# A change to a kernel

A Trainium2 kernel in raw Bass. Each change is traced through the code before it is run; then its result is given, and at the end why.

## The inputs

From the reference program:

~~~python
kernel_name = 'mk_conv_seq_d2_conv_nhwc64_f43b41'
~~~

The reference program's inputs, by name, type and shape:

~~~text
x: float32 [8, 64, 64, 64]
L0_conv_wf: float32 [64, 8]
L0_conv_bf: float32 [8]
L0_conv_wg: float32 [64, 8]
L0_conv_bg: float32 [8]
L0_conv_wh: float32 [64, 64]
L0_conv_bh: float32 [64]
L0_conv_gamma: float32 []
L1_conv_Wq: float32 [64, 64]
L1_conv_bq: float32 [64]
L1_conv_Wk: float32 [64, 64]
L1_conv_bk: float32 [64]
L1_conv_Wv: float32 [64, 64]
L1_conv_bv: float32 [64]
L1_conv_gamma: float32 [1]
~~~

## The kernel

This version passes the check below. Parts that the changes do not touch are left out, as marked.

~~~python
from contextlib import ExitStack
import concourse.bass as bass
from concourse import mybir
F32 = mybir.dt.float32
F16 = mybir.dt.float16
BF16 = mybir.dt.bfloat16
I32 = mybir.dt.int32
ALU = mybir.AluOpType
ACT = mybir.ActivationFunctionType
AX_X = mybir.AxisListType.X
ds = bass.ds
P = 128
BANK = 512
EXPONENT_BITS = 0x7F800000
HALF_TOP = 14
def attention_pair_kernel(nc, x, wf, bf, wg, bg, wh, bh, gamma0, wq, bq, wk, bk, wv, bv, gamma1, out):
    B, H, W, C = x.shape
    N = H * W
    CK = wf.shape[1]
    T = N // P
    C1 = C + 1
    NQ = N // BANK
    CH = 2 * BANK
    NCH = N // CH
    BPC = CH // P
    KS = 4 * CK
    KM = KS + 2
    HIGH = 2 * KS
    KX = HIGH + KS + 1
    UP = 12
    MAX_UP = 15
    GFW = 2 * CK
    PW = GFW + C
    TR = BANK // P
    RND = T // TR
    RT = T // BPC
    ATN = N // BANK
    ATS = T * ATN
    U0 = 8
    U1 = 2 * NCH
    LAG0 = 5
    LAG1 = 7
    STEPS0, STEPS1 = NCH * T, T * NCH
    FREE_ST, FREE_A, FREE_E0, FREE_S1, FREE_E1 = 2, 4, U0, 2, U1
    FREE = 1
    EARLY = U0 // 4
    LAST = T - U0
    MROW_AT = LAST + 2
    TURN_AT = LAG0 + 1
    SUMS = 4
    SQ = CH // SUMS
    GROUP = 4
    ADDS = T // GROUP * (GROUP - 1) - 1
    TILES = BPC * ATN
    assert BPC == EARLY * (T // U0) and B % 2 == 0
# ... lines 56 to 58 left out
    with ExitStack() as ctx:
        def sb(name, shape, dt):
            return ctx.enter_context(nc.sbuf_tensor(name, shape, dt))
        def sem(name):
            return ctx.enter_context(nc.semaphore(name))
        score_banks = ctx.enter_context(nc.psum_tensor("score_banks", [P, 4, BANK], F32))
        sum_banks = ctx.enter_context(nc.psum_tensor("sum_banks", [P, 4, BANK], F32))
# ... lines 66 to 68 left out
        w0 = sb("w0", [C1, PW], F32)
# ... lines 70 to 75 left out
        gammas = sb("gammas", [P, 2], F32)
        ident = sb("ident", [P, P], F32)
        ident_h = sb("ident_h", [P, P], F16)
# ... lines 79 to 95 left out
        c_stack = sb("c_stack", [P, 2, BPC, KM], F16)
        g_tr = sb("g_tr", [P, 2, N], F16)
        f_tr = sb("f_tr", [P, 2, N], F16)
        tile_max = sb("tile_max", [P, BPC, ATN], F32)
        row_max0 = sb("row_max0", [P, BPC], F32)
        max_rest = sb("max_rest", [P, BPC], F32)
        inv_sum0 = sb("inv_sum0", [P, BPC], F32)
        inv_gam0 = sb("inv_gam0", [P, BPC], F32)
        v_sb = sb("v_sb", [P, BANK], F32)
        e_sum = sb("e_sum", [P, 2, CH], F32)
        d_sb = sb("d_sb", [P, SQ], F32)
        att0 = sb("att0", [P, BPC, C], F32)
        e_whole = sb("e_whole", [P, U1, CH], F32)
        o_tr = sb("o_tr", [P, NCH, BANK], F32)
# ... lines 110 to 141 left out
        a_ready, a_used = sem("a_ready"), sem("a_used")
        max_split, mrow_ps, mrow_sb = sem("max_split"), sem("mrow_ps"), sem("mrow_sb")
        st_ready, exp0_done, pv0_done = sem("st_ready"), sem("exp0_done"), sem("pv0_done")
        att0_ready, x_mid_ready = sem("att0_ready"), sem("x_mid_ready")
        bound_sent, bound_ps, w1s_ready = sem("bound_sent"), sem("bound_ps"), sem("w1s_ready")
        v1_ps, v1_sb = sem("v1_ps"), sem("v1_sb")
        qk_ps, high_done, low_done = sem("qk_ps"), sem("high_done"), sem("low_done")
        k_copied = [sem(f"k_copied_{j}") for j in range(NCH)]
        s_ready, bias_ready, exp1_done, pv1_done = sem("s_ready"), sem("bias_ready"), sem("exp1_done"), sem("pv1_done")
        below_ready, chunk_w_ready, y_ready = sem("below_ready"), sem("chunk_w_ready"), sem("y_ready")
        dve_step = sem("dve_step")
        v0_copied, d0_copied, turned0 = sem("v0_copied"), sem("d0_copied"), sem("turned0")
        e_added = sem("e_added")
        v_scaled_ready = sem("v_scaled_ready")
        o_act, o_dve, o_ps = sem("o_act"), sem("o_dve"), sem("o_ps")
        block = ctx.enter_context(nc.Block())
        N_W = 14
        def wait_x_tr(eng, image, layer, r=RT - 1):
            eng.wait_ge(xt_act[layer], image * RT + r + 1)
            eng.wait_ge(xt_dve[layer], image * RT + r + 1)
        def loads(image, early=False):
            return image + 1 if early else image * 2
        g_cols = g_tr[:, :, :].rearrange("k a n -> k (a n)")
        def on_pool(i):
            return i % GROUP != GROUP - 1
        def adds_with(i):
            return max((GROUP - 1) * (i // GROUP) + i % GROUP, 1)
        def half_of_blocks(r, odd):
            return x_tr[0:C, r * CH:(r + 1) * CH].rearrange("c (k a n) -> c k a n", a=2, n=P)[:, :, odd, :]
        def half_of_chunk(slot, odd):
            return e_whole[:, slot, :].rearrange("p (k a n) -> p k a n", a=2, n=P)[:, :, odd, :]
        @block.sync
        def _(sp):
            def load(image, first_block):
                sp.dma_start(x_in[:, first_block:first_block + T, :], x_t[image]).then_inc(x_loaded, 16)
            for col, w_, b_ in ((0, wg, bg), (CK, wf, bf), (GFW, wh, bh)):
                n = w_.shape[1]
                sp.dma_start(w0[0:C, col:col + n], w_).then_inc(w_in, 16)
                sp.dma_start(w0[C:C1, col:col + n], b_.unsqueeze(0)).then_inc(w_in, 16)
            load(0, 0)
            for k, w_, b_ in ((0, wq, bq), (1, wk, bk)):
                sp.dma_start(w1[0:C, k, :], w_).then_inc(w_in, 16)
                sp.dma_start(w1[C:C1, k, :], b_.unsqueeze(0)).then_inc(w_in, 16)
            sp.dma_start(w1v[0:C, :], wv).then_inc(w_in, 16)
            sp.dma_start(w1v[C:C1, :], bv.unsqueeze(0)).then_inc(w_in, 16)
            sp.dma_start(gammas[:, 0:1], gamma0.partition_broadcast(P)).then_inc(w_in, 16)
            sp.dma_start(gammas[:, 1:2], gamma1.partition_broadcast(P)).then_inc(w_in, 16)
            sp.wait_ge(xt_ps[0], RT)
            load(1 % B, 0)
            sp.wait_ge(xt_ps[0], 2 * RT)
            load(0, BPC)
            with sp.Fori(0, B) as image:
                ahead, following = (image + 2) % B, (image + 1) % B
                sp.wait_ge(x_mid_ready, image * NCH + NCH - 1 + FREE)
                load(ahead, 0)
                sp.wait_ge(xt_ps[1], (image + 1) * RT)
                load(following, BPC)
                for j in range(NCH):
                    cols = slice(j * CH, (j + 1) * CH)
                    for part, done in ((k_high, high_done), (k_low, low_done)):
                        sp.wait_ge(done, 2 * (image * NQ + (j + 1) * (CH // BANK)))
                        sp.dma_start(part[0:C, cols], part[C:P, cols]).then_inc(k_copied[j], 16)
                for j in range(NCH):
                    sp.wait_ge(y_ready, image * NCH + j + 1 + FREE)
                    sp.dma_start(out_t[image, :, j * BPC:(j + 1) * BPC, :],
                                 x_mid[:, j * BPC:(j + 1) * BPC, :]).then_inc(y_stored, 16)
            sp.wait_ge(x_loaded, (3 + 2 * B) * 16)
            sp.wait_ge(y_stored, 16 * (NCH * B + FREE))
        @block.gpsimd
        def _(pool):
            nc.gpsimd.memset(ident[:], 0.0).then_inc(ident_zero, 1)
            pool.wait_ge(ident_zero, 1)
            nc.gpsimd.affine_select(out=ident[:], in_=ident[:], compare_op=ALU.not_equal, fill=1.0, base=0,
# ... lines 215 to 235 left out
            def stack_g(image):
                pool.wait_ge(fg_abs_ready, image + 1)
                pool.sem_inc(pool_go, 1)
                nc.gpsimd.partition_all_reduce(fg_top[:, :], fg_abs[:, :], P,
                                               bass.bass_isa.ReduceOp.max).then_inc(fg_top_ready, 1)
                for half, (part, ready) in enumerate(((fg_high, high_ready), (fg_low, low_ready))):
                    pool.wait_ge(ready, image + 1)
                    src = part[:, :, 0, :].unsqueeze(2).to_broadcast([P, T, 2, CK])
                    one = ones_h[:, :].unsqueeze(2).unsqueeze(3).to_broadcast([P, T, 2, CK])
                    for col in (0, HIGH):
                        dst = g_stack[:, :, col:col + KS].rearrange("p t (r a c) -> p t r a c", r=2, a=2)[:, :, :, half, :]
                        nc.gpsimd.tensor_tensor(dst, src, one, ALU.mult).then_inc(g_stacked, 1)
            def add_probs(image, q, i):
                step = image * NCH * T + q * T + i
                acc = e_sum[:, q % 2, :]
                if i == 0:
                    return
                pool.wait_ge(exp0_done, step + 1 + FREE_ST)
                if i == 1:
                    pool.wait_ge(pv0_done, (image * NCH + max(q - 1, 0)) * T + FREE_E0)
                    nc.gpsimd.tensor_tensor(acc, e_whole[:, 0, :], e_whole[:, 1, :], ALU.add).then_inc(e_added, 1)
                    return
                pool.wait_ge(e_added, (image * NCH + q) * ADDS + adds_with(i) - 1)
                nc.gpsimd.tensor_tensor(acc, acc, e_whole[:, i % U0, :], ALU.add).then_inc(e_added, 1)
            def residual(image, q):
                pool.wait_ge(x_loaded, 16 * (2 * image + 3))
                pool.wait_ge(y_stored, (image * NCH + FREE) * 16)
                pool.wait_ge(att0_ready, image * NCH + q + 1 + FREE)
                nc.gpsimd.tensor_tensor(x_mid[:, q * BPC:(q + 1) * BPC, :], att0[:, :, :],
                                        x_in[:, (q + 1) * BPC:(q + 2) * BPC, :], ALU.add).then_inc(x_mid_ready, 1)
# ... lines 266 to 278 left out
        def _(pe):
            def transposes(image, layer, src):
                for r in range(RT):
                    if layer == 1:
                        pe.wait_ge(x_mid_ready, image * NCH + r + 1 + FREE)
                        pe.wait_ge(pj_act if r % 2 == 0 else pj_dve, (image + 2) * (RND // 2) + (RND - 4 + r) // 2 + 1)
                    for k in range(BPC // 2):
                        t = r * BPC + 2 * k
                        mm = nc.tensor.transpose(score_banks[:, r, k * P:(k + 1) * P],
                                                 src[:, t:t + 2, :].rearrange("p a c -> p (a c)"), ident[:, :])
                    mm.then_inc(xt_ps[layer], 1)
            def project0(image, par, early):
                pe.wait_ge(x_loaded, 16 * loads(image, early))
                transposes(image, 0, x_in)
                for r in range(RND):
                    if r < RT:
                        wait_x_tr(pe, image, 0, r)
                    if r >= 4:
                        pe.wait_ge(pj_act if r % 2 == 0 else pj_dve, image * (RND // 2) + (r - 4) // 2 + 1)
                    for k in range(TR):
                        t = r * TR + k
                        mm = nc.tensor.matmul(score_banks[:, r % 4, k * P:k * P + PW], x_tr[:, t * P:(t + 1) * P],
                                              w0[:, :], start=True, stop=True)
                    mm.then_inc(pj_ps, 1)
            def transpose_stacks(image, rounds=range(NCH)):
                for r in rounds:
                    for src, stacked, used, ready, which in ((f_stack, f_stacked, ft_sb, ft_ps, 0),
                                                             (g_stack, g_stacked, gt_sb, gt_ps, 1)):
                        if r == 0:
                            pe.wait_ge(stacked, (image + 1) * 4)
                        if r >= 2:
                            pe.wait_ge(used, image * NCH + r - 1)
                        bank = sum_banks[:, 2 * (r % 2) + which, :].bitcast(F16)
                        for k in range(BPC):
                            mm = nc.tensor.transpose(bank[:, k * P:(k + 1) * P], src[:, r * BPC + k, :], ident_h[:, :])
                        mm.then_inc(ready, 1)
            def max_pass_tiles(ahead, blk, js, banks=2):
                image, par, q = ahead
                for j in js:
                    pe.wait_ge(a_used, image * ATS + q * TILES + blk * ATN + j + 1 + FREE_A - banks)
                    nc.tensor.matmul(sum_banks[:, (2 + j % banks) % 4, :],
                                     g_tr[HIGH:KX, par, q * CH + blk * P:q * CH + (blk + 1) * P],
                                     f_tr[HIGH:KX, par, j * BANK:(j + 1) * BANK], start=True, stop=True).then_inc(a_ready, 1)
            def max_rows(ahead, tiles_ahead):
                image, par, q = ahead
                pe.wait_ge(a_used, image * ATS + (q + 1) * TILES + tiles_ahead + FREE_A)
                pe.wait_ge(max_split, image * NCH + q + 1)
                for k in range(BPC):
                    mm = nc.tensor.matmul(sum_banks[0:KM, 2 + k // 4, (k % 4) * P:(k % 4 + 1) * P],
                                          c_stack[:, q % 2, k, :], ident_h[:, :], start=True, stop=True)
                mm.then_inc(mrow_ps, 1)
            def scores0(image, par, q, i, ahead=None, blk=None, js=()):
                pe.wait_ge(exp0_done, image * NCH * T + q * T + i + 1)
                for h in range(2):
                    mm = nc.tensor.matmul(score_banks[:, 2 * (i % 2) + h, :], f_tr[0:KM, par, i * P:(i + 1) * P],
                                          g_tr[0:KM, par, q * CH + h * BANK:q * CH + (h + 1) * BANK],
                                          start=True, stop=True)
                    if h == 1:
                        mm.then_inc(st_ready, 1)
                    if js:
                        max_pass_tiles(ahead, blk, js[h:h + 1])
            def open_sums(banks):
                for j in range(banks):
                    nc.tensor.matmul(sum_banks[:, j, :], zeros[:, :],
                                     zeros[:, :].unsqueeze(1).to_broadcast([P, BANK // P, P]), start=True, stop=True,
                                     skip_group_check=True)
            def values0(image, par, q, i):
                pe.wait_ge(exp0_done, image * NCH * T + q * T + i + 1 + FREE_ST)
                if i == 0:
                    pe.wait_ge(att0_ready, image * NCH + q + FREE)
                first, final = i == 0, i == T - 1
                for half in range(2):
                    mm = nc.tensor.matmul(sum_banks[half * C:(half + 1) * C, 0, :], proj[:, par, i, GFW:PW],
                                          e_whole[:, i % U0, half * BANK:(half + 1) * BANK], start=first, stop=final,
                                          skip_group_check=True)
                    if half == 1 and on_pool(i):
                        mm.then_inc(pv0_done, 1)
                if not on_pool(i):
                    mm = sum_of(e_whole[:, i % U0, :], i == GROUP - 1, False)
                    if not final:
                        mm.then_inc(pv0_done, 1)
                if final:
                    pe.wait_ge(e_added, (image * NCH + q + 1) * ADDS)
                    sum_of(e_sum[:, q % 2, :], False, True).then_inc(pv0_done, 1)
            def sum_of(terms, first, final):
                for c in range(SUMS):
                    rows = slice(c * (P // SUMS), (c + 1) * (P // SUMS))
                    mm = nc.tensor.matmul(sum_banks[rows, 1, 0:SQ], ones_w[:, :], terms[:, c * SQ:(c + 1) * SQ],
                                          start=first, stop=final, skip_group_check=True)
                return mm
            def turn0(image, q):
                pe.wait_ge(v0_copied, image * NCH + q + 1)
                for k in range(BANK // P):
                    nc.tensor.transpose(sum_banks[:, 0, k * P:(k + 1) * P], v_sb[:, k * P:(k + 1) * P], ident[:, :])
                pe.wait_ge(d0_copied, image * NCH + q + 1)
                for k in range(SQ // P):
                    mm = nc.tensor.transpose(sum_banks[:, 1, k * P:(k + 1) * P], d_sb[:, k * P:(k + 1) * P], ident[:, :])
                mm.then_inc(turned0, 1)
            def after(image, par, q):
                return (image, par, q) if q < NCH else (image + 1, 1 - par, q - NCH)
            def chunk0(image, par, q):
                if q == 0:
                    pe.wait_ge(exp1_done, image * STEPS1 + FREE_S1)
                pe.wait_ge(mrow_sb, image * NCH + q + 1)
                for i in range(T):
                    tiles = range(2 * (i % 4), 2 * (i % 4) + 2)
                    if q == 0 and i == 0:
                        pe.wait_ge(y_ready, image * NCH + FREE)
                    if i < LAST:
                        scores0(image, par, q, i, after(image, par, q + 1), EARLY + i // 4, tiles)
                    elif i != MROW_AT + 1:
                        scores0(image, par, q, i, after(image, par, q + 2), (i - LAST) // 4, tiles)
                    else:
                        scores0(image, par, q, i)
                    if q > 0 and i < LAG0:
                        values0(image, par, q - 1, T - LAG0 + i)
                    elif q > 0 and i == TURN_AT:
                        turn0(image, q - 1)
                    elif q > 0 and i in (TURN_AT + 1, TURN_AT + 2):
                        for k in range(2):
                            values0(image, par, q, 2 * (i - TURN_AT - 1) + k)
                    elif i >= LAG0 and (q == 0 or i > TURN_AT):
                        values0(image, par, q, i - LAG0)
                    if i == MROW_AT:
                        max_rows(after(image, par, q + 1), 2 * (MROW_AT - LAST + 1))
                    elif i == MROW_AT + 1:
                        pe.wait_ge(mrow_sb, image * NCH + q + 2)
                        max_pass_tiles(after(image, par, q + 2), (i - LAST) // 4, tiles)
            def scores1(image, i, k, u):
                pe.wait_ge(exp1_done, image * STEPS1 + k + 1)
                for h in range(2):
                    col = (u % NCH) * CH + h * BANK
                    bank = score_banks[:, 2 * (u % 2) + h, :]
                    nc.tensor.matmul(bank, q_split[:, ds(i * P, P)], k_high[:, col:col + BANK], start=True, stop=False)
                    mm = nc.tensor.matmul(bank, q_split[:, ds(i * P, P)], k_low[:, col:col + BANK],
                                          start=False, stop=True)
                mm.then_inc(s_ready, 1)
            def values1(image, t, u):
                t, u = t + u // U1, u % U1
                i, j = t * 2 + u // NCH, u % NCH
                if j == 0:
                    pe.wait_ge(v_scaled_ready, image * T + i + 1)
                pe.wait_ge(exp1_done, image * STEPS1 + t * U1 + u + 1 + FREE_S1)
                for half in range(2):
                    mm = nc.tensor.matmul(sum_banks[half * C:(half + 1) * C, j, :].rearrange("c (k n) -> c k n", n=P),
                                          v_scaled[:, u // NCH, j, :], half_of_chunk(u, half),
                                          start=False, stop=True, skip_group_check=True)
                mm.then_inc(pv1_done, 1)
            def turn_back(image):
                for j in range(NCH):
                    pe.wait_ge(o_act if j % 2 == 0 else o_dve, image * (NCH // 2) + j // 2 + 1)
                    for k in range(BANK // P):
                        mm = nc.tensor.transpose(sum_banks[:, j, k * P:(k + 1) * P], o_tr[:, j, k * P:(k + 1) * P],
                                                 ident[:, :])
                    mm.then_inc(o_ps, 1)
            pe.wait_ge(ident_ready, 1)
            pe.wait_ge(const_ready, 10)
            pe.wait_ge(w_in, 16 * N_W)
            for image in range(2):
                project0(image, image, True)
                pe.wait_ge(pj_act, (image + 1) * (RND // 2))
                pe.wait_ge(pj_dve, (image + 1) * (RND // 2))
                transpose_stacks(image)
                pe.wait_ge(ft_sb, (image + 1) * NCH)
                pe.wait_ge(gt_sb, (image + 1) * NCH)
            for chunk, blocks in ((0, BPC), (1, EARLY)):
                for blk in range(blocks):
                    max_pass_tiles((0, 0, chunk), blk, range(ATN), 4)
            max_rows((0, 0, 0), EARLY * ATN)
            def image_steps(image, par):
                for q in range(NCH):
                    chunk0(image, par, q)
                for i in range(T - LAG0, T):
                    values0(image, par, NCH - 1, i)
                turn0(image, NCH - 1)
                pe.wait_ge(exp0_done, (image + 1) * NCH * T + FREE_ST)
                project0(image + 2, par, False)
                transposes(image, 1, x_mid)
                for r in range(NCH):
                    wait_x_tr(pe, image, 1, r)
                    for k in range(BPC):
                        t = r * BPC + k
                        mm = nc.tensor.matmul(score_banks[:, r, k * C:(k + 1) * C], x_tr[:, t * P:(t + 1) * P],
                                              w1v[:, :], start=True, stop=True)
                    mm.then_inc(v1_ps, 1)
                    if r == NCH - 2:
                        pe.wait_ge(bound_sent, image + 1)
                        nc.tensor.matmul(sum_banks[:, 0, 0:1], bound_in[:, :].to_broadcast([C1, P]), ones[:, :],
                                         start=True, stop=True).then_inc(bound_ps, 1)
                pe.wait_ge(w1s_ready, image + 1)
                pe.wait_ge(mrow_sb, (image + 1) * NCH + 1)
                pe.wait_ge(att0_ready, (image + 1) * NCH + FREE)
                pe.wait_ge(a_used, ((image + 1) * NCH + 1) * TILES + EARLY * ATN + FREE_A)
                for c in range(NQ):
                    if c < 4:
                        pe.wait_ge(v1_sb, image * NCH + c + 1)
                    else:
                        pe.wait_ge(low_done, 2 * (image * NQ + c - 3))
                    nc.tensor.matmul(score_banks[:, c % 4, :], w1s[:, :], x_tr[:, c * BANK:(c + 1) * BANK],
                                     start=True, stop=True).then_inc(qk_ps, 1)
                def steps1(t, first):
                    for u in range(U1):
                        if first and u < 2:
                            pe.wait_ge(low_done, 2 * ((image + 1) * NQ - 2 + 2 * u))
                        if first and u < NCH:
                            pe.wait_ge(k_copied[u], 32 * (image + 1))
                        scores1(image, t * 2 + u // NCH, t * U1 + u, u)
                        if first and 0 < u <= NCH:
                            transpose_stacks(image + 2, [u - 1])
                        if first and u == LAG1:
                            pe.wait_ge(ft_sb, (image + 3) * NCH)
                            pe.wait_ge(gt_sb, (image + 3) * NCH)
                            open_sums(NCH)
                        if not first or u >= LAG1:
                            values1(image, t, u - LAG1)
                steps1(0, True)
                with pe.Fori(1, T // 2) as t:
                    steps1(t, False)
                for u in range(U1 - LAG1, U1):
                    values1(image, T // 2 - 1, u)
                turn_back(image)
# ... lines 500 to 503 left out
        def _(act):
            def transposed(image, layer):
                for r in range(RT):
                    act.wait_ge(xt_ps[layer], image * RT + r + 1)
                    nc.scalar.copy(half_of_blocks(r, 0), score_banks[0:C, r, :].rearrange("c (k n) -> c k n", n=P)
                                   ).then_inc(xt_act[layer], 1)
            def max_rows(chunk, place):
                act.wait_ge(mrow_ps, chunk + 1)
                nc.scalar.copy(g_cols[KS:KM, place * CH:(place + 1) * CH].rearrange("p (a n) -> p a n", a=2),
                               sum_banks[KS:KM, 2:4, :]).then_inc(mrow_sb, 1)
            def copy_values0(image, q):
                act.wait_ge(pv0_done, (image * NCH + q + 1) * T + FREE_E0)
                nc.scalar.copy(v_sb[:, :], sum_banks[:, 0, :]).then_inc(v0_copied, 1)
            def chunk0(image, par, q):
                for i in range(T):
                    step = image * NCH * T + q * T + i
                    act.wait_ge(st_ready, step + 1)
                    act.wait_ge(pv0_done, step + 1)
                    if on_pool(i) and i >= U0:
                        act.wait_ge(e_added, (image * NCH + q) * ADDS + adds_with(i - U0))
                    elif on_pool(i) and q > 0:
                        act.wait_ge(e_added, (image * NCH + q - 1) * ADDS + adds_with(T + i - U0))
                    nc.scalar.activation(e_whole[:, i % U0, :].rearrange("p (a n) -> p a n", a=2),
                                         score_banks[:, 2 * (i % 2):2 * (i % 2) + 2, :],
                                         ACT.Exp, bias=no_bias[:, 0:1], scale=down0[:, par:par + 1]
                                         ).then_inc(exp0_done, 1)
                    if q > 0 and i == LAG0:
                        copy_values0(image, q - 1)
                    if i == MROW_AT:
                        max_rows(image * NCH + q + 1, (par * NCH + q + 1) % (2 * NCH))
            def project0(image, par):
                transposed(image, 0)
                for r in range(0, RND, 2):
                    act.wait_ge(pj_ps, image * RND + r + 1)
                    nc.scalar.copy(proj[:, par, r * TR:(r + 1) * TR, 0:PW],
                                   score_banks[:, r % 4, :].rearrange("p (k n) -> p k n", k=TR)[:, :, 0:PW]
                                   ).then_inc(pj_act, 1)
            def stack_f(image):
                for half, (part, ready) in enumerate(((fg_high, high_ready), (fg_low, low_ready))):
                    act.wait_ge(ready, image + 1)
                    src = part[:, :, 1, :].unsqueeze(2).to_broadcast([P, T, 2, CK])
                    for col in (2 * CK * half, HIGH + 2 * CK * half):
                        dst = f_stack[:, :, col:col + 2 * CK].rearrange("p t (r c) -> p t r c", r=2)
                        nc.scalar.copy(dst, src).then_inc(f_stacked, 1)
            def transposed_f(image, par, rounds=range(NCH)):
                for r in rounds:
                    act.wait_ge(ft_ps, image * NCH + r + 1)
                    nc.scalar.copy(f_tr[:, par, r * CH:(r + 1) * CH],
                                   sum_banks[:, 2 * (r % 2), :].bitcast(F16)).then_inc(ft_sb, 1)
            act.wait_ge(const_ready, 10)
            for image in range(2):
                project0(image, image)
                stack_f(image)
                transposed_f(image, image)
            max_rows(0, 0)
            def image_steps(image, par):
                for q in range(NCH):
                    chunk0(image, par, q)
                copy_values0(image, NCH - 1)
                project0(image + 2, par)
                transposed(image, 1)
                for r in range(NCH):
                    act.wait_ge(v1_ps, image * NCH + r + 1)
                    nc.scalar.copy(v1[:, r * BPC:(r + 1) * BPC, :],
                                   score_banks[:, r, :].rearrange("p (k c) -> p k c", k=BPC)).then_inc(v1_sb, 1)
                    if r == NCH - 2:
                        stack_f(image + 2)
                for c in range(NQ):
                    act.wait_ge(qk_ps, image * NQ + c + 1)
                    for dst, rows in ((q_split, slice(0, C)), (k_high, slice(C, P))):
                        nc.scalar.copy(dst[rows, c * BANK:(c + 1) * BANK], score_banks[rows, c % 4, :]
                                       ).then_inc(high_done, 1)
                def steps1(t, first):
                    for u in range(U1):
                        step = image * STEPS1 + t * U1 + u
                        act.wait_ge(bias_ready, step + 1)
                        act.wait_ge(pv1_done, step + 1)
                        nc.scalar.activation(e_whole[:, u, :].rearrange("p (a n) -> p a n", a=2),
                                             score_banks[:, 2 * (u % 2):2 * (u % 2) + 2, :],
                                             ACT.Exp, bias=exp_bias[:, u:u + 1], scale=down[:, 0:1],
                                             accum_out=part_sum[:, u // NCH, u % NCH:u % NCH + 1]
                                             ).then_inc(exp1_done, 1)
                        if u % NCH == NCH - 1:
                            odd = u // NCH
                            act.wait_ge(below_ready, image * T + t * 2 + odd + 1)
                            nc.scalar.activation(chunk_w[:, odd, :], below_max[:, odd, :], ACT.Exp
                                                 ).then_inc(chunk_w_ready, 1)
                        if first and 0 < u <= NCH:
                            transposed_f(image + 2, par, [u - 1])
                steps1(0, True)
                with act.Fori(1, T // 2) as t:
                    steps1(t, False)
                act.wait_ge(pv1_done, (image + 1) * STEPS1 + FREE_E1)
                for j in range(0, NCH, 2):
                    nc.scalar.copy(o_tr[:, j, :], sum_banks[:, j, :]).then_inc(o_act, 1)
            with act.Fori(0, B // 2) as two:
                for par in range(2):
                    image_steps(two * 2 + par, par)
        @block.vector
        def _(dve):
            class Chain:
                base, n = 0, 0
                def count(self, ins):
                    ins.then_inc(dve_step, 1)
                    self.n += 1
                def link(self, ins):
                    self.count(ins)
                    self.wait()
                def wait(self):
                    dve.wait_ge(dve_step, self.base + self.n)
            chain = Chain()
            nc.vector.memset(x_tr[C:C1, :], 1.0).then_inc(const_ready, 1)
            nc.vector.memset(x_abs[C:C1, :], 1.0).then_inc(const_ready, 1)
            dve.wait_ge(w_in, 16 * N_W)
            chain.link(nc.vector.tensor_reduce(w_row[:, :], w1[:, :, :], mybir.AxisListType.XY, ALU.add,
                                               apply_absolute_value=True))
            START = chain.n
            LINK_PIECES, LINK_MAX, LINK_ATT = 6, 2, 2
            LINK_BOUND, LINK_CHUNK, LINK_BELOW, LINK_W = 8, 1, 1, 3
            LINK_BLOCK = NCH * LINK_CHUNK + LINK_BELOW + LINK_W
            L0 = NCH * (LINK_MAX + LINK_ATT)
            BETWEEN = LINK_PIECES + LINK_BOUND
            PER_IMAGE = L0 + BETWEEN + T * LINK_BLOCK
            def transposed(image, layer):
                for r in range(RT):
                    dve.wait_ge(xt_ps[layer], image * RT + r + 1)
                    nc.vector.tensor_copy(half_of_blocks(r, 1), score_banks[C:P, r, :]
                                          .rearrange("c (k n) -> c k n", n=P)).then_inc(xt_dve[layer], 1)
            def block_max(chunk, blk, js, banks=2):
                for j in js:
                    dve.wait_ge(a_ready, chunk * TILES + blk * ATN + j + 1)
                    nc.vector.reduce_max(tile_max[:, blk, j:j + 1], sum_banks[:, (2 + j % banks) % 4, :], AX_X
                                         ).then_inc(a_used, 1)
            def copy_sums0(image, q):
                dve.wait_ge(pv0_done, (image * NCH + q + 1) * T + FREE_E0)
                nc.vector.tensor_copy(d_sb[:, :], sum_banks[:, 1, 0:SQ]).then_inc(d0_copied, 1)
            def chunk0(image, par, q):
                ahead = image * NCH + q + 1
                for i in range(T):
                    tiles = range(2 * (i % 4), 2 * (i % 4) + 2)
                    if i < LAST:
                        block_max(ahead, EARLY + i // 4, tiles)
                    else:
                        block_max(ahead + 1, (i - LAST) // 4, tiles)
                    if q > 0 and i == LAG0:
                        copy_sums0(image, q - 1)
                    if q > 0 and i == TURN_AT:
                        attention0(image, q - 1)
                    if i == LAST - 1:
                        split_max(ahead, (par * NCH + q + 1) % (2 * NCH))
            def split_max(chunk, place):
                dve.wait_ge(a_used, (chunk + 1) * TILES + FREE_A)
                c_high, c_low = c_stack[:, place % 2, :, KS], c_stack[:, place % 2, :, KS + 1]
                chain.link(nc.vector.reduce_max(row_max0[:, :], tile_max[:, :, :], AX_X))
                chain.link(nc.vector.tensor_scalar(c_high, row_max0[:, :], -2.0 ** -MAX_UP, None, ALU.mult))
                nc.vector.scalar_tensor_tensor(c_low, row_max0[:, :], -2.0 ** -MAX_UP, c_high,
                                               ALU.mult, ALU.subtract).then_inc(max_split, 1)
            def attention0(image, q):
                dve.wait_ge(turned0, image * NCH + q + 1)
                dve.wait_ge(x_mid_ready, image * NCH + q + FREE)
                sums = sum_banks[:, 1, 0:SQ].rearrange("p (k c r) -> p c k r", k=SQ // P, c=SUMS)[:, :, :, 0]
                values = sum_banks[:, 0, :].rearrange("p (k a c) -> p a k c", a=2, c=C)
                chain.link(nc.vector.reciprocal(inv_sum0[:, :].rearrange("p (c k) -> p c k", c=SUMS), sums))
                chain.link(nc.vector.tensor_scalar(inv_gam0[:, :], inv_sum0[:, :], gammas[:, 0:1], None, ALU.mult))
                nc.vector.tensor_tensor(att0[:, :, :].rearrange("p (a k) c -> p a k c", a=2), values,
                                        inv_gam0[:, :].rearrange("p (a k) -> p a k", a=2).unsqueeze(3)
                                        .to_broadcast([P, 2, BPC // 2, C]), ALU.mult).then_inc(att0_ready, 1)
            def rebase(value):
                chain.base, chain.n = value, 0
            def project0(image, par):
                transposed(image, 0)
                for r in range(1, RND, 2):
                    dve.wait_ge(pj_ps, image * RND + r + 1)
                    nc.vector.tensor_copy(proj[:, par, r * TR:(r + 1) * TR, 0:PW],
                                          score_banks[:, r % 4, :].rearrange("p (k n) -> p k n", k=TR)[:, :, 0:PW]
                                          ).then_inc(pj_dve, 1)
            def pieces(image, par):
# ... lines 681 to 683 left out
                nc.vector.tensor_reduce(fg_abs[:, :], proj[:, par, :, 0:GFW].rearrange("p t (a c) -> p a t c", a=2),
                                        mybir.AxisListType.XY, ALU.max, apply_absolute_value=True).then_inc(fg_abs_ready, 1)
                dve.wait_ge(fg_top_ready, image + 1)
                chain.link(nc.vector.tensor_scalar(fg_top1[:, :], fg_top[:, :], 2.0 ** -100, None, ALU.max))
# ... lines 688 to 698 left out
            def transposed_g(image, par, rounds=range(NCH)):
                for r in rounds:
                    dve.wait_ge(gt_ps, image * NCH + r + 1)
                    nc.vector.tensor_copy(g_tr[:, par, r * CH:(r + 1) * CH],
                                          sum_banks[:, 2 * (r % 2) + 1, :].bitcast(F16)).then_inc(gt_sb, 1)
            dve.wait_ge(const_ready, 10)
            for image in range(2):
# ... lines 706 to 751 left out
                def weigh_chunks(i, par):
                    dve.wait_ge(chunk_w_ready, image * T + i + 1)
                    dve.wait_ge(exp1_done, image * STEPS1 + (i + 1) * NCH + FREE_S1)
                    chain.link(nc.vector.tensor_tensor_reduce(
                        out=part_scr[:, :], in0=part_sum[:, par, :], in1=chunk_w[:, par, :], scale=1.0, scalar=0.0,
                        op0=ALU.mult, op1=ALU.add, accum_out=row_sum1[:, par:par + 1]))
                    chain.link(nc.vector.reciprocal(inv_sum1[:, par:par + 1], row_sum1[:, par:par + 1]))
                    chain.count(nc.vector.tensor_scalar(norm_w[:, par, :], chunk_w[:, par, :], inv_sum1[:, par:par + 1],
                                                       None, ALU.mult))
                def weigh_values(i, par):
                    dve.wait_ge(pv1_done, image * NCH * T + i * NCH + FREE_E1 - NCH)
                    nc.vector.tensor_tensor(v_scaled[:, par, :, :],
                                            v1[:, i, :].unsqueeze(1).to_broadcast([P, NCH, C]),
                                            norm_w[:, par, :].unsqueeze(2).to_broadcast([P, NCH, C]), ALU.mult
                                            ).then_inc(v_scaled_ready, 1)
# ... lines 767 to 812 left out
_INS = ['x', 'L0_conv_wf', 'L0_conv_bf', 'L0_conv_wg', 'L0_conv_bg', 'L0_conv_wh', 'L0_conv_bh', 'L0_conv_gamma',
        'L1_conv_Wq', 'L1_conv_bq', 'L1_conv_Wk', 'L1_conv_bk', 'L1_conv_Wv', 'L1_conv_bv', 'L1_conv_gamma']
def kernel(**inputs):
# ... lines 816 to 821 left out
    for name in _INS:
        a = _np.ascontiguousarray(inputs[name])
        arrays[f"in_{name}_dram"] = a
        args.append(nc.dram_tensor(f"in_{name}_dram", a.shape, _mybir.dt.from_np(a.dtype), kind="ExternalInput").ap())
    shape = tuple(inputs['x'].shape)
    args.append(nc.dram_tensor("out_0_dram", shape, _mybir.dt.float32, kind="ExternalOutput").ap())
# ... lines 828 to 831 left out
~~~

## The check

Each version is built for the chip and then run in the instruction-level simulator with its race detector on. The run must end, and the outputs must be finite and agree with the reference within bounds. A version can fail by a data race, a semaphore race, a deadlock, NaN or inf, wrong values, a read of memory that it has not written, or a refusal by the build. The simulator fills memory that was never written with NaN and refuses most reads of bytes that still belong to an earlier tile.

## Change 1, to the kernel above

~~~diff
--- before.py
+++ after.py
@@ -38,7 +38,7 @@
     ATS = T * ATN
     U0 = 8
     U1 = 2 * NCH
-    LAG0 = 5
+    LAG0 = 4
     LAG1 = 7
     STEPS0, STEPS1 = NCH * T, T * NCH
     FREE_ST, FREE_A, FREE_E0, FREE_S1, FREE_E1 = 2, 4, U0, 2, U1
@@ -46,7 +46,8 @@
     EARLY = U0 // 4
     LAST = T - U0
     MROW_AT = LAST + 2
-    TURN_AT = LAG0 + 1
+    TURN_AT = 7
+    DELAY = 1
     SUMS = 4
     SQ = CH // SUMS
     GROUP = 4
@@ -100,7 +101,6 @@
         row_max0 = sb("row_max0", [P, BPC], F32)
         max_rest = sb("max_rest", [P, BPC], F32)
         inv_sum0 = sb("inv_sum0", [P, BPC], F32)
-        inv_gam0 = sb("inv_gam0", [P, BPC], F32)
         v_sb = sb("v_sb", [P, BANK], F32)
         e_sum = sb("e_sum", [P, 2, CH], F32)
         d_sb = sb("d_sb", [P, SQ], F32)
@@ -150,7 +150,7 @@
         s_ready, bias_ready, exp1_done, pv1_done = sem("s_ready"), sem("bias_ready"), sem("exp1_done"), sem("pv1_done")
         below_ready, chunk_w_ready, y_ready = sem("below_ready"), sem("chunk_w_ready"), sem("y_ready")
         dve_step = sem("dve_step")
-        v0_copied, d0_copied, turned0 = sem("v0_copied"), sem("d0_copied"), sem("turned0")
+        h_weighted, v0_full, v0_copied, d0_copied, turned0 = sem("h_weighted"), sem("v0_full"), sem("v0_copied"), sem("d0_copied"), sem("turned0")
         e_added = sem("e_added")
         v_scaled_ready = sem("v_scaled_ready")
         o_act, o_dve, o_ps = sem("o_act"), sem("o_dve"), sem("o_ps")
@@ -319,13 +319,21 @@
                     nc.tensor.matmul(sum_banks[:, (2 + j % banks) % 4, :],
                                      g_tr[HIGH:KX, par, q * CH + blk * P:q * CH + (blk + 1) * P],
                                      f_tr[HIGH:KX, par, j * BANK:(j + 1) * BANK], start=True, stop=True).then_inc(a_ready, 1)
-            def max_rows(ahead, tiles_ahead):
-                image, par, q = ahead
-                pe.wait_ge(a_used, image * ATS + (q + 1) * TILES + tiles_ahead + FREE_A)
+            def max_rows(image, q):
+                step = image * NCH * T + q * T + MROW_AT
                 pe.wait_ge(max_split, image * NCH + q + 1)
+                pe.wait_ge(exp0_done, step - 1 + 1 + FREE_ST)
+                half = 2 * ((MROW_AT + 1) % 2)
                 for k in range(BPC):
-                    mm = nc.tensor.matmul(sum_banks[0:KM, 2 + k // 4, (k % 4) * P:(k % 4 + 1) * P],
-                                          c_stack[:, q % 2, k, :], ident_h[:, :], start=True, stop=True)
+                    mm = nc.tensor.matmul(score_banks[0:KM, half + k // 4, (k % 4) * P:(k % 4 + 1) * P],
+                                          c_stack[:, (q + 1) % 2, k, :], ident_h[:, :], start=True, stop=True)
+                mm.then_inc(mrow_ps, 1)
+            def first_max_rows():
+                pe.wait_ge(a_used, TILES + EARLY * ATN + FREE_A)
+                pe.wait_ge(max_split, 1)
+                for k in range(BPC):
+                    mm = nc.tensor.matmul(score_banks[0:KM, k // 4, (k % 4) * P:(k % 4 + 1) * P],
+                                          c_stack[:, 0, k, :], ident_h[:, :], start=True, stop=True)
                 mm.then_inc(mrow_ps, 1)
             def scores0(image, par, q, i, ahead=None, blk=None, js=()):
                 pe.wait_ge(exp0_done, image * NCH * T + q * T + i + 1)
@@ -345,34 +353,38 @@
             def values0(image, par, q, i):
                 pe.wait_ge(exp0_done, image * NCH * T + q * T + i + 1 + FREE_ST)
                 if i == 0:
-                    pe.wait_ge(att0_ready, image * NCH + q + FREE)
-                first, final = i == 0, i == T - 1
+                    pe.wait_ge(v0_copied, image * NCH + q)
                 for half in range(2):
                     mm = nc.tensor.matmul(sum_banks[half * C:(half + 1) * C, 0, :], proj[:, par, i, GFW:PW],
-                                          e_whole[:, i % U0, half * BANK:(half + 1) * BANK], start=first, stop=final,
+                                          e_whole[:, i % U0, half * BANK:(half + 1) * BANK], start=i == 0, stop=i == T - 1,
                                           skip_group_check=True)
-                    if half == 1 and on_pool(i):
-                        mm.then_inc(pv0_done, 1)
-                if not on_pool(i):
-                    mm = sum_of(e_whole[:, i % U0, :], i == GROUP - 1, False)
-                    if not final:
-                        mm.then_inc(pv0_done, 1)
-                if final:
-                    pe.wait_ge(e_added, (image * NCH + q + 1) * ADDS)
-                    sum_of(e_sum[:, q % 2, :], False, True).then_inc(pv0_done, 1)
+                if i == T - 1:
+                    mm.then_inc(v0_full, 1)
+                    return
+                if on_pool(i):
+                    mm.then_inc(pv0_done, 1)
+                    return
+                if i == GROUP - 1:
+                    pe.wait_ge(d0_copied, image * NCH + q)
+                sum_of(e_whole[:, i % U0, :], i == GROUP - 1, False).then_inc(pv0_done, 1)
+            def last_sums0(image, q):
+                sum_of(e_whole[:, (T - 1) % U0, :], False, False)
+                pe.wait_ge(e_added, (image * NCH + q + 1) * ADDS)
+                sum_of(e_sum[:, q % 2, :], False, True).then_inc(pv0_done, 1)
             def sum_of(terms, first, final):
                 for c in range(SUMS):
                     rows = slice(c * (P // SUMS), (c + 1) * (P // SUMS))
                     mm = nc.tensor.matmul(sum_banks[rows, 1, 0:SQ], ones_w[:, :], terms[:, c * SQ:(c + 1) * SQ],
                                           start=first, stop=final, skip_group_check=True)
                 return mm
-            def turn0(image, q):
+            def turn0(image, q, step):
+                pe.wait_ge(exp0_done, step - 1 + 1 + FREE_ST)
                 pe.wait_ge(v0_copied, image * NCH + q + 1)
                 for k in range(BANK // P):
-                    nc.tensor.transpose(sum_banks[:, 0, k * P:(k + 1) * P], v_sb[:, k * P:(k + 1) * P], ident[:, :])
+                    nc.tensor.transpose(score_banks[:, 0, k * P:(k + 1) * P], v_sb[:, k * P:(k + 1) * P], ident[:, :])
                 pe.wait_ge(d0_copied, image * NCH + q + 1)
                 for k in range(SQ // P):
-                    mm = nc.tensor.transpose(sum_banks[:, 1, k * P:(k + 1) * P], d_sb[:, k * P:(k + 1) * P], ident[:, :])
+                    mm = nc.tensor.transpose(score_banks[:, 1, k * P:(k + 1) * P], d_sb[:, k * P:(k + 1) * P], ident[:, :])
                 mm.then_inc(turned0, 1)
             def after(image, par, q):
                 return (image, par, q) if q < NCH else (image + 1, 1 - par, q - NCH)
@@ -384,26 +396,28 @@
                     tiles = range(2 * (i % 4), 2 * (i % 4) + 2)
                     if q == 0 and i == 0:
                         pe.wait_ge(y_ready, image * NCH + FREE)
+                    if q > 0 and i == TURN_AT + 1:
+                        pe.wait_ge(att0_ready, image * NCH + q + FREE)
+                    if i == MROW_AT + 1:
+                        pe.wait_ge(mrow_sb, image * NCH + q + 2)
                     if i < LAST:
                         scores0(image, par, q, i, after(image, par, q + 1), EARLY + i // 4, tiles)
-                    elif i != MROW_AT + 1:
+                    else:
                         scores0(image, par, q, i, after(image, par, q + 2), (i - LAST) // 4, tiles)
+                    if i == MROW_AT:
+                        max_rows(image, q)
+                    if q == 0 or i > TURN_AT:
+                        if i >= LAG0:
+                            values0(image, par, q, i - LAG0)
+                    elif i < LAG0:
+                        values0(image, par, q - 1, T - LAG0 + i)
+                    elif i == LAG0:
+                        last_sums0(image, q - 1)
                     else:
-                        scores0(image, par, q, i)
-                    if q > 0 and i < LAG0:
-                        values0(image, par, q - 1, T - LAG0 + i)
-                    elif q > 0 and i == TURN_AT:
-                        turn0(image, q - 1)
-                    elif q > 0 and i in (TURN_AT + 1, TURN_AT + 2):
-                        for k in range(2):
-                            values0(image, par, q, 2 * (i - TURN_AT - 1) + k)
-                    elif i >= LAG0 and (q == 0 or i > TURN_AT):
-                        values0(image, par, q, i - LAG0)
-                    if i == MROW_AT:
-                        max_rows(after(image, par, q + 1), 2 * (MROW_AT - LAST + 1))
-                    elif i == MROW_AT + 1:
-                        pe.wait_ge(mrow_sb, image * NCH + q + 2)
-                        max_pass_tiles(after(image, par, q + 2), (i - LAST) // 4, tiles)
+                        values0(image, par, q, i - LAG0 - DELAY)
+                        if i == TURN_AT:
+                            turn0(image, q - 1, image * NCH * T + q * T + i)
+                            values0(image, par, q, i - LAG0)
             def scores1(image, i, k, u):
                 pe.wait_ge(exp1_done, image * STEPS1 + k + 1)
                 for h in range(2):
@@ -434,6 +448,7 @@
             pe.wait_ge(ident_ready, 1)
             pe.wait_ge(const_ready, 10)
             pe.wait_ge(w_in, 16 * N_W)
+            pe.wait_ge(h_weighted, 1)
             for image in range(2):
                 project0(image, image, True)
                 pe.wait_ge(pj_act, (image + 1) * (RND // 2))
@@ -444,13 +459,15 @@
             for chunk, blocks in ((0, BPC), (1, EARLY)):
                 for blk in range(blocks):
                     max_pass_tiles((0, 0, chunk), blk, range(ATN), 4)
-            max_rows((0, 0, 0), EARLY * ATN)
+            first_max_rows()
             def image_steps(image, par):
                 for q in range(NCH):
                     chunk0(image, par, q)
                 for i in range(T - LAG0, T):
                     values0(image, par, NCH - 1, i)
-                turn0(image, NCH - 1)
+                last_sums0(image, NCH - 1)
+                turn0(image, NCH - 1, (image + 1) * NCH * T)
+                pe.wait_ge(att0_ready, (image + 1) * NCH + FREE)
                 pe.wait_ge(exp0_done, (image + 1) * NCH * T + FREE_ST)
                 project0(image + 2, par, False)
                 transposes(image, 1, x_mid)
@@ -507,16 +524,18 @@
                     act.wait_ge(xt_ps[layer], image * RT + r + 1)
                     nc.scalar.copy(half_of_blocks(r, 0), score_banks[0:C, r, :].rearrange("c (k n) -> c k n", n=P)
                                    ).then_inc(xt_act[layer], 1)
-            def max_rows(chunk, place):
+            def max_rows(chunk, place, bank):
                 act.wait_ge(mrow_ps, chunk + 1)
                 nc.scalar.copy(g_cols[KS:KM, place * CH:(place + 1) * CH].rearrange("p (a n) -> p a n", a=2),
-                               sum_banks[KS:KM, 2:4, :]).then_inc(mrow_sb, 1)
+                               score_banks[KS:KM, bank:bank + 2, :]).then_inc(mrow_sb, 1)
             def copy_values0(image, q):
-                act.wait_ge(pv0_done, (image * NCH + q + 1) * T + FREE_E0)
+                act.wait_ge(v0_full, image * NCH + q + 1)
                 nc.scalar.copy(v_sb[:, :], sum_banks[:, 0, :]).then_inc(v0_copied, 1)
             def chunk0(image, par, q):
                 for i in range(T):
                     step = image * NCH * T + q * T + i
+                    if i == MROW_AT:
+                        max_rows(image * NCH + q + 1, (par * NCH + q + 1) % (2 * NCH), 2 * ((i + 1) % 2))
                     act.wait_ge(st_ready, step + 1)
                     act.wait_ge(pv0_done, step + 1)
                     if on_pool(i) and i >= U0:
@@ -527,10 +546,8 @@
                                          score_banks[:, 2 * (i % 2):2 * (i % 2) + 2, :],
                                          ACT.Exp, bias=no_bias[:, 0:1], scale=down0[:, par:par + 1]
                                          ).then_inc(exp0_done, 1)
-                    if q > 0 and i == LAG0:
+                    if q > 0 and i == LAG0 - 1:
                         copy_values0(image, q - 1)
-                    if i == MROW_AT:
-                        max_rows(image * NCH + q + 1, (par * NCH + q + 1) % (2 * NCH))
             def project0(image, par):
                 transposed(image, 0)
                 for r in range(0, RND, 2):
@@ -555,7 +572,7 @@
                 project0(image, image)
                 stack_f(image)
                 transposed_f(image, image)
-            max_rows(0, 0)
+            max_rows(0, 0, 0)
             def image_steps(image, par):
                 for q in range(NCH):
                     chunk0(image, par, q)
@@ -617,8 +634,9 @@
             dve.wait_ge(w_in, 16 * N_W)
             chain.link(nc.vector.tensor_reduce(w_row[:, :], w1[:, :, :], mybir.AxisListType.XY, ALU.add,
                                                apply_absolute_value=True))
+            nc.vector.tensor_scalar(w0[:, GFW:PW], w0[:, GFW:PW], gammas[0:C1, 0:1], None, ALU.mult).then_inc(h_weighted, 1)
             START = chain.n
-            LINK_PIECES, LINK_MAX, LINK_ATT = 6, 2, 2
+            LINK_PIECES, LINK_MAX, LINK_ATT = 6, 2, 1
             LINK_BOUND, LINK_CHUNK, LINK_BELOW, LINK_W = 8, 1, 1, 3
             LINK_BLOCK = NCH * LINK_CHUNK + LINK_BELOW + LINK_W
             L0 = NCH * (LINK_MAX + LINK_ATT)
@@ -661,12 +679,11 @@
             def attention0(image, q):
                 dve.wait_ge(turned0, image * NCH + q + 1)
                 dve.wait_ge(x_mid_ready, image * NCH + q + FREE)
-                sums = sum_banks[:, 1, 0:SQ].rearrange("p (k c r) -> p c k r", k=SQ // P, c=SUMS)[:, :, :, 0]
-                values = sum_banks[:, 0, :].rearrange("p (k a c) -> p a k c", a=2, c=C)
+                sums = score_banks[:, 1, 0:SQ].rearrange("p (k c r) -> p c k r", k=SQ // P, c=SUMS)[:, :, :, 0]
+                values = score_banks[:, 0, :].rearrange("p (k a c) -> p a k c", a=2, c=C)
                 chain.link(nc.vector.reciprocal(inv_sum0[:, :].rearrange("p (c k) -> p c k", c=SUMS), sums))
-                chain.link(nc.vector.tensor_scalar(inv_gam0[:, :], inv_sum0[:, :], gammas[:, 0:1], None, ALU.mult))
                 nc.vector.tensor_tensor(att0[:, :, :].rearrange("p (a k) c -> p a k c", a=2), values,
-                                        inv_gam0[:, :].rearrange("p (a k) -> p a k", a=2).unsqueeze(3)
+                                        inv_sum0[:, :].rearrange("p (a k) -> p a k", a=2).unsqueeze(3)
                                         .to_broadcast([P, 2, BPC // 2, C]), ALU.mult).then_inc(att0_ready, 1)
             def rebase(value):
                 chain.base, chain.n = value, 0
~~~

### Trace

**Step 1. The diff by hunk.**
- `LAG0` 5→4, `TURN_AT` fixed at 7, `DELAY = 1`.
- `inv_gam0` goes; `h_weighted` and `v0_full` are new semaphores.
- PE `max_rows(image, q)` writes `score_banks` instead of `sum_banks` 2–3; its `a_used` wait goes, and its `max_split` count changes meaning. `first_max_rows` uses score banks 0–1.
- `values0` waits on `v0_copied`/`d0_copied`, raises `v0_full` at i = T-1; `last_sums0` holds the closing sums and the last `pv0_done`.
- `turn0` writes score banks 0–1.
- `chunk0` (PE) is reordered, with a new `att0_ready` wait and the `mrow_sb` wait moved ahead of the scores.
- `image_steps` (PE) gains `last_sums0` and an `att0_ready` wait.
- ACT: `max_rows` takes a bank and moves ahead of exp 26; `copy_values0` waits on `v0_full` and runs at i = 3.
- DVE: h columns of `w0` are scaled by gamma0; `LINK_ATT` 2→1; `attention0` reads score banks.

**Step 2. Numbers.** The assert `BPC == EARLY * (T // U0)` with BPC = 8, EARLY = 2 gives T = 32, so NCH = 4, ATN = 8, TILES = 64, ADDS = 23, LAST = 24, MROW_AT = 26, SQ = 256. FREE credits are the initial semaphore values.

**Step 3. PE order for q > 0.** i = 0..3: `values0(q-1, 28..31)`. i = 4: `last_sums0(q-1)`. i = 5, 6, 7: `values0(q, 0, 1, 2)`; at 7 also `turn0` and `values0(q, 3)`. i = 8: `values0(q, 4)`, and so on to 27 at i = 31. All 32 occur once. For q = 0, i = 4 starts at 0 and i = 31 reaches 27, so the next chunk's 28 continues correctly.

**Step 4. `pv0_done`.** Tiles 0..30 increment once each, tile 31 through `last_sums0`: 32 a chunk. ACT's `wait_ge(pv0_done, step + 1)` with credit 8 asks for tiles through step-8. At i = 7 that includes `last_sums0(q-1)`, which reads slot 31 % 8 = 7, the slot exp 7 overwrites. That closes the reuse of the slot. At i = 11 it needs tile 3, issued at PE step 7.

**Step 5. Sum bank 0.** `values0(q, 0)` uses `start=True`; could ACT still be copying q-1? `pe.wait_ge(v0_copied, image * NCH + q)` requires that copy. ACT copies after exp 3, waiting for `v0_full` = image·4+q, raised by tile 31 at PE step 3. PE reaches that after scores 3, and tile 31 depends on the previous chunk's exp. No cycle. While ACT reads bank 0, `last_sums0` writes bank 1, a different bank.

**Step 6. Sum bank 1.** DVE copies it at its i = 4 once `last_sums0` has counted. PE tiles 0..2 touch bank 0 only, since `on_pool` holds. Tile 3 opens bank 1 with `start=True` after `wait_ge(d0_copied, image * NCH + q)`. Four 32-row slices each start in their own quadrant, as the zero-region rule permits.

**Step 7. `turn0` into score banks 0–1.** At i = 7, scores 7 occupy banks 2–3. The wait is step+2, credit 2, so exps through step 6 are complete; banks 0–1 are free. DVE reads them in `attention0`, and PE waits `att0_ready >= image*NCH + q + FREE` before scores 8. `attention0(q-1)` raises precisely that value. ACT's exp 7 reads banks 2–3 meanwhile: no collision. Does turn0 depend on Pool work behind Pool's residual? Exp 6 needs `adds_with(30)` = 23 adds of q-1, not of q, so no cycle arises there. The Pool loop's placement of `residual` is left out.

**Step 8. Max rows bank.** At i = 26 scores use banks 0–1, `half` = 2·(27 % 2) = 2. The exp wait of step+2 means exp 25, last reader of banks 2–3, is done. ACT copies rows `KS:KM` from banks 2–3 before exp 26, and PE waits `mrow_sb` = image·4+q+2 before scores 27. The initial copy gives 1, so chunk q gives that count. ACT's earlier waiting is satisfied by PE's `max_rows`, which needs only exp 25 and DVE tiles. No deadlock.

**Step 9. `max_split`.** The former call passed `after(q + 1)`, hence waited for image·4+q+2. The new `pe.wait_ge(max_split, image * NCH + q + 1)` is one lower. On the first trip, q = 0, it asks 1, already met by `split_max(0)`, while the matmul reads `c_stack[:, 1]`, written by `split_max(1)` at DVE i = 23. Is the write ordered otherwise? Before `max_rows`, PE's scores 26 issue tiles 4 and 5 of chunk 2. Tile 5 waits `a_used >= 128 + 5 + 1 + 4 - 2` = 136, less credit 4: 132 reductions. Reduction 132 is tile 3 of chunk 2, which DVE issues at i = 25, after the `c_low` write of i = 23.

**Step 10. Does that reduction imply the write?** The Trainium skill's page on VectorE says the next op does not start until the pipe empties, apart from ops that are not held; its TensorE page calls ACT/DVE queues strict FIFO. Its stale-read warning concerns a same-engine read right after a write; here four reductions of 512 columns, each with an `a_ready` wait, lie between, and the reader is PE after a completion semaphore. So the order appears to hold, with the nominal wait useless. A detector that credits only the write's own semaphore would call this a race. At q = 3 the target chunk is (image+1, 1) and the same arithmetic holds.

**Step 11. Reuse of `c_stack`.** DVE rewrites a half two chunks later. PE issues later tiles after its `max_rows`, and DVE waits on their `a_ready`; the page on TensorE states that matmuls complete in program order. Closed.

**Step 12. Start.** `first_max_rows` waits 64+16+4 `a_used`, so all opening reductions are over before sum banks 0–1 are used; score banks 0–1 were released by the `pj_act`/`pj_dve` waits. `chunk0` waits `mrow_sb >= 1` before scores.

**Step 13. Gamma.** `w_in` totals 6+4+2+2 = 14 loads, covering `w0` and `gammas`; DVE waits for all, scales rows 0..64 (bias included), and PE waits `h_weighted` before projecting. Scaling h instead of 1/sum gives the same product. f and g columns stay untouched. `attention0` now has one linked op, matching `LINK_ATT = 1`; the new scaling uses no `dve_step`.

**Step 14. End of image.** Tiles 28..31, `last_sums0`, `turn0` with every exp done, then `att0_ready >= (image+1)*4 + 1` before `project0` reuses score banks. `pj` writes are thus behind DVE's reads. DVE's order of `attention0` and `project0` in its `image_steps` is left out. Bank 0's later `bound` matmul follows `v0_copied`.

**Step 15. Operands.** ACT reads PSUM from partition 32 and writes SBUF partition 32; fp32 transposes fit one bank each (512 and 256 columns). PE and DVE operands are legal.

**Step 16. Weighing.** The one weak place is the lowered `max_split` wait, a possible data race if the `a_used` route is not credited. The line closing it is `pe.wait_ge(a_used, image * ATS + q * TILES + blk * ATN + j + 1 + FREE_A - banks)`, through DVE's order. All other moved banks close on explicit waits. The forecast is a pass, with a data race on `c_stack` as the main alternative.

Verdict before the run: it passes the check (chance of passing: 70 in 100).

### Result

The version passed the check.

## Why change 1 passed

A near version failed with a data race:

~~~text
PsumBankConflict: PSUM bank conflict (core 0): DVE READ(score_banks) and the earlier PE WRITE(score_banks) both use PSUM bank 1, partitions 0-31, and nothing orders them: the earlier instruction is PE instruction #1288 and engine DVE is only synchronized with PE instructions through #1280.
Prior Instruction I-4433 :  PE Matmult out=[dt.float32@score_banks_set+896:[[2048, 128], [1, 128]]] in=[dt.float32@ident_set:[[128, 128], [1, 128]], dt.float32@x_in_set+896:[[2560, 128], [1, 128]]] start_tensor_calc=True stop_tensor_calc=True is_transpose=True tile_size=(128, 128) tile_position=(0, 0)  update:S[xt_ps_0]++1
[cut]
~~~

From that version to this one:

~~~diff
--- before.py
+++ after.py
@@ -468,4 +468,5 @@
                 last_sums0(image, NCH - 1)
                 turn0(image, NCH - 1, (image + 1) * NCH * T)
+                pe.wait_ge(att0_ready, (image + 1) * NCH + FREE)
                 pe.wait_ge(exp0_done, (image + 1) * NCH * T + FREE_ST)
                 project0(image + 2, par, False)
~~~

The place most easily broken is the end of an image. There `turn0(image, NCH - 1, ...)` now leaves the turned values and sums in score banks 0 and 1, which `attention0` on DVE must read, and PE's next work, `transposes(image, 0, x_in)` inside `project0`, writes the same banks. `pe.wait_ge(att0_ready, (image + 1) * NCH + FREE)` makes PE wait for the last `attention0`.

The near version lacks only that line. Of the waits that remain, `exp0_done` counts ACT work, and `x_loaded` in `project0` reaches back, through SP's `x_mid_ready` wait, only to the residual of chunk NCH - 2; neither covers DVE's last read. Its message names a DVE read of bank 1 against the x_in transpose at `score_banks_set+896`: 896 = 512 + 384, so r = 1, k = 3. Eight transposes (r = 0 and 1) separate #1280, likely the last of `turn0`, from #1288. The reader is likely the reciprocal over `sums` in `attention0`.

In the kernel before the change, `turn0` wrote `sum_banks`, so these transposes touched other banks. The rule comes from the message: PE and DVE accesses to one PSUM bank and quadrant need an order. The Trainium skill's page on PSUM says the same of the chip and calls the collision a hardware error. A chip run: not run.

The max rows also hold: the `a_used` wait of scores 26 covers the lowered `max_split` wait.

The trace in hindsight. The forecast was right. Step 14 decided it: it names the `att0_ready` wait before `project0` reuses the score banks. It speaks of `pj` writes, while the first writes at risk are the `xt_ps` transposes, which the same line also holds back. Step 15's partition 32 rests on `CK`, which is `wf.shape[1]`, 8 by the printed inputs. Step 2's credits and step 9's first `split_max` rest on left-out lines.

Step 9's count recomputes: 128 + 5 + 1 + 4 - 2 = 136, less 4 is 132 reductions, the last issued at i = 25, after the split at i = 23. The pass settles the doubt of steps 10 and 16 for the checker: that order is accepted. It settles nothing about the chip.

To carry over. When a result is moved into PSUM banks that another phase also writes, check at every place where it is produced, the tail after the loop included, that the next writer waits for a semaphore that covers the reader's read and not only for the previous user of the bank.
